# Attention-times-values: the last diagonal block of each query chunk moved from split float32r products to one whole fp32 matmul, with the buffers and semaphore counts that follow

A Trainium2 kernel in raw Bass, reviewed for correctness before it was run.

## The reference

~~~python
import numpy as np
import jax
import jax.numpy as jnp
def _softmax(x, axis=-1):
    return jax.nn.softmax(x, axis=axis)
def _gelu(x):
    return jax.nn.gelu(x, approximate=True)
def _silu(x):
    return jax.nn.silu(x)
def _sigmoid(x):
    return jax.nn.sigmoid(x)
def _layernorm(x, axis=-1, eps=1e-05):
    m = jnp.mean(x, axis=axis, keepdims=True)
    v = jnp.var(x, axis=axis, keepdims=True)
    return (x - m) / jnp.sqrt(v + eps)
def _scatter_add(tgt, idx, src, axis=0):
    return tgt.at[idx].add(src)
def _segment_sum(src, seg, n):
    return jax.ops.segment_sum(src, seg, n)
kernel_name = 'mk_adaln_d1_jaxref_r8_361d2b'
def setup_inputs(seed: int=0):
    np.random.seed(seed)
    _w = jnp.asarray
    def _L0_attn_setup():
        import jax, jax.numpy as jnp
        import numpy as np
        import math
        B, T, E = (2, 256, 256)
        G, QPG, D = (4, 4, 128)
        def sinusoidal_pe(t, d, dtype):
            pos = jnp.arange(t, dtype=jnp.float32)[:, None]
            i = jnp.arange(0, d, 2, dtype=jnp.float32)
            inv_freq = jnp.exp(-(jnp.log(10000.0) * i / d))
            ang = pos * inv_freq
            pe = jnp.zeros((t, d), dtype=jnp.float32)
            pe = pe.at[:, 0::2].set(jnp.sin(ang)).at[:, 1::2].set(jnp.cos(ang))
            return pe.astype(dtype)
        key = jax.random.key(seed)
        ks = jax.random.split(key, 6)
        s = lambda fan_in: 1.0 / math.sqrt(fan_in)
        return {'x': jax.random.normal(ks[0], (B, T, E), dtype=jnp.float32), 'wq': jax.random.uniform(ks[1], (E, G * QPG * D), jnp.float32, -s(E), s(E)), 'bq': jax.random.uniform(ks[2], (G * QPG * D,), jnp.float32, -s(E), s(E)), 'wkv': jax.random.uniform(ks[3], (E, 2 * G * D), jnp.float32, -s(E), s(E)), 'bkv': jax.random.uniform(ks[4], (2 * G * D,), jnp.float32, -s(E), s(E)), 'wo': jax.random.uniform(ks[5], (G * QPG * D, E), jnp.float32, -s(G * QPG * D), s(G * QPG * D))}
    _L0_attn_in = _L0_attn_setup()
    def _L0_ffn_setup():
        import jax, jax.numpy as jnp
        import numpy as np
        NUM_EXPERTS_PER_TOK = 2
        key = jax.random.key(seed)
        k1, k2, k3, k4 = jax.random.split(key, 4)
        B, S, D, O, E = (4, 256, 256, 256, 8)
        x = jax.random.normal(k1, (B, S, D), dtype=jnp.float32)
        gate_w = jax.random.normal(k2, (E, D), dtype=jnp.float32) * (1.0 / np.sqrt(D))
        expert_w = jax.random.normal(k3, (E, O, D), dtype=jnp.float32) * (1.0 / np.sqrt(D))
        expert_b = jax.random.normal(k4, (E, O), dtype=jnp.float32) * 0.01
        return {'x': x, 'gate_w': gate_w, 'expert_w': expert_w, 'expert_b': expert_b}
    _L0_ffn_in = _L0_ffn_setup()
    _L0_c = _w((lambda *s: np.random.randn(*s).astype(np.float32) * 0.05)(2, 256))
    _L0_wmod = _w((lambda *s: np.random.randn(*s).astype(np.float32) * 0.05)(256, 6 * 256) * 256 ** (-0.5))
    _d = {'L0_attn_x': _L0_attn_in['x'], 'L0_attn_wq': _L0_attn_in['wq'], 'L0_attn_bq': _L0_attn_in['bq'], 'L0_attn_wkv': _L0_attn_in['wkv'], 'L0_attn_bkv': _L0_attn_in['bkv'], 'L0_attn_wo': _L0_attn_in['wo'], 'L0_ffn_gate_w': _L0_ffn_in['gate_w'], 'L0_ffn_expert_w': _L0_ffn_in['expert_w'], 'L0_ffn_expert_b': _L0_ffn_in['expert_b'], 'L0_c': _L0_c, 'L0_wmod': _L0_wmod}
    _x0 = _d['L0_attn_x']
    _d['L0_attn_x'] = jax.random.normal(jax.random.fold_in(jax.random.key(seed), 1), (2, 1024, 256), dtype=_x0.dtype)
    del _x0
    return _d
def reference(L0_attn_x, L0_attn_wq, L0_attn_bq, L0_attn_wkv, L0_attn_bkv, L0_attn_wo, L0_ffn_gate_w, L0_ffn_expert_w, L0_ffn_expert_b, L0_c, L0_wmod):
    def _L0_attn_ref(x, wq, bq, wkv, bkv, wo):
        import jax, jax.numpy as jnp
        import numpy as np
        import math
        B, T, E = (2, 256, 256)
        G, QPG, D = (4, 4, 128)
        def sinusoidal_pe(t, d, dtype):
            pos = jnp.arange(t, dtype=jnp.float32)[:, None]
            i = jnp.arange(0, d, 2, dtype=jnp.float32)
            inv_freq = jnp.exp(-(jnp.log(10000.0) * i / d))
            ang = pos * inv_freq
            pe = jnp.zeros((t, d), dtype=jnp.float32)
            pe = pe.at[:, 0::2].set(jnp.sin(ang)).at[:, 1::2].set(jnp.cos(ang))
            return pe.astype(dtype)
        b, t, e = x.shape
        q = (x @ wq + bq).reshape(b, t, G, QPG, D).transpose(0, 2, 3, 1, 4)
        kv = (x @ wkv + bkv).reshape(b, t, G, 1, 2 * D).transpose(0, 2, 3, 1, 4)
        k, v = (kv[..., :D], kv[..., D:])
        pe = sinusoidal_pe(t, D, x.dtype)
        q = q + pe
        k = k + pe
        scores = jnp.einsum('bgqtd,bgksd->bgqts', q, k) / math.sqrt(D)
        causal = jnp.tril(jnp.ones((t, t), dtype=bool))
        scores = jnp.where(causal, scores, -jnp.inf)
        probs = jax.nn.softmax(scores, axis=-1)
        out = jnp.einsum('bgqts,bgksd->btgqd', probs, v).reshape(b, t, G * QPG * D)
        return out @ wo
    def _L0_ffn_ref(x, gate_w, expert_w, expert_b):
        import jax, jax.numpy as jnp
        import numpy as np
        NUM_EXPERTS_PER_TOK = 2
        B, S, D = x.shape
        xf = x.reshape(B * S, D)
        gate_logits = xf @ gate_w.T
        top_vals, top_idx = jax.lax.top_k(gate_logits, NUM_EXPERTS_PER_TOK)
        w = jax.nn.softmax(top_vals.astype(jnp.float32), axis=-1).astype(x.dtype)
        y_all = jnp.einsum('td,eod->teo', xf, expert_w) + expert_b[None, :, :]
        y_sel = jnp.take_along_axis(y_all, top_idx[:, :, None], axis=1)
        out = jnp.sum(y_sel * w[:, :, None], axis=1)
        return out.reshape(B, S, -1)
    x = L0_attn_x
    mod = (_silu(L0_c) @ L0_wmod).reshape(L0_c.shape[0], 6, 1, -1)
    sa, ca, ga, sb, cb, gb = (mod[:, 0], mod[:, 1], mod[:, 2], mod[:, 3], mod[:, 4], mod[:, 5])
    ga = (2 * (ga >= 0) - 1) * jnp.maximum(jnp.abs(ga), 0.25)
    gb = (2 * (gb >= 0) - 1) * jnp.maximum(jnp.abs(gb), 0.25)
    h = _layernorm(x, axis=-1) * (1 + ca) + sa
    x = x + ga * _L0_attn_ref(h, L0_attn_wq, L0_attn_bq, L0_attn_wkv, L0_attn_bkv, L0_attn_wo)
    h = _layernorm(x, axis=-1) * (1 + cb) + sb
    x = x + gb * _L0_ffn_ref(h, L0_ffn_gate_w, L0_ffn_expert_w, L0_ffn_expert_b)
    return x
_drawn_inputs = setup_inputs
def setup_inputs(seed=0):
    import zlib
    import numpy as np
    out = dict(_drawn_inputs(seed))
    spreads = {}
    factors = {'L0_attn_wq': 6.173,
     'L0_attn_bq': 8.0,
     'L0_attn_wkv': 3.393,
     'L0_attn_bkv': 5.693,
     'L0_attn_wo': 3.031,
     'L0_ffn_expert_b': 38.134}
    for name, (base, spread) in spreads.items():
        noise = np.random.default_rng([zlib.crc32(name.encode()), seed]).standard_normal(out[name].shape)
        drawn = base * np.exp(spread * noise) if base else spread * noise
        out[name] = jnp.asarray(drawn.astype(out[name].dtype))
    for name, factor in factors.items():
        out[name] = (out[name] * factor).astype(out[name].dtype)
    return out
~~~

## The kernel before

This version passed the check below.

Parts that the change does not touch are left out, as marked.

~~~python
from contextlib import ExitStack
import numpy as np
import concourse.bass as bass
from concourse import mybir
F32 = mybir.dt.float32
F32R = mybir.dt.float32r
U32 = mybir.dt.uint32
ALU = mybir.AluOpType
ACT = mybir.ActivationFunctionType
AXIS_X = mybir.AxisListType.X
P = 128
B, T, E = 2, 1024, 256
G, QPG, D = 4, 4, 128
HEADS = G * QPG
KE = E // P
NT = T // P
CH = 512
NC = T // CH
TPC = CH // P
EXPERTS, O = 8, 256
EPS = 1e-5
SCALE = float(1.0 / np.sqrt(np.float32(D)))
MASKED = -3.0e38
FREE = 2
MIX = [0, 2, 1, 3, 4, 5, 6, 7]
BANK_READ = [max(MIX.index(2 * i), MIX.index(2 * i + 1)) + 1 for i in range(EXPERTS // 2)]
SA, CA, GA, SB, CB, GB = range(6)
STEPS = [(c, j) for c in range(NC) for j in range((c + 1) * TPC)]
NS = len(STEPS)
PT = 3
LAG = 2
LAST_STEP = [max(q for q in range(NS) if STEPS[q][0] == c) for c in range(NC)]
KEYS_POOL = 4
SECOND_HIDDEN = [2, 5, 6, 7]
FIRST_KEYS = 3
SECOND_MODULATION = [1, 2, 6, 7]
FIRST_TURN = 2
PIECES = []
for _i in range(NT):
    _w = (_i + 1) * P
    if _w <= CH:
        PIECES.append((_i, 0, max(_w, 2 * P), True))
    else:
        _a = CH if _w - CH >= 2 * P else _w - 2 * P
        PIECES += [(_i, 0, _a, False), (_i, _a, _w - _a, True)]
assert len(PIECES) == NS
FIRST_PIECE = [next(q for q in range(NS) if PIECES[q][0] == i) for i in range(NT)]
def score_offset(i):
    w = (i + 1) * P
    return CH - PIECES[FIRST_PIECE[i]][2] if w > CH else 0
def prob_offset(i):
    return P * i * (i + 1) // 2
PROBS = prob_offset(NT)
def position_table():
    f = np.float32
    pos = np.arange(T, dtype=f)[:, None]
    i = np.arange(0, D, 2, dtype=f)
    inv_freq = np.exp(-(np.log(f(10000.0)) * i / f(D))).astype(f)
    ang = (pos * inv_freq).astype(f)
    pe = np.zeros((T, D), f)
    pe[:, 0::2] = np.sin(ang)
    pe[:, 1::2] = np.cos(ang)
    return np.ascontiguousarray(pe.T)
def adaln_block(nc, x, wq, bq, wkv, bkv, wo, gate_w, expert_w, expert_b, c_in, wmod, out):
    ctx = ExitStack()
    with ctx:
        def sem(name):
            return ctx.enter_context(nc.semaphore(name))
        top = [-(-nc.sbuf_base // 64) * 64]
        def at(name, shape, dt, offset):
            return nc.alloc_sbuf_tensor_at(name, shape, dt, offset=offset)
        def sb(name, shape, dt=F32):
            size = int(np.prod(shape[1:])) * 4
            offset = top[0]
            top[0] = -(-(offset + size) // 32) * 32
            assert top[0] <= nc.sbuf_usable_end, (name, top[0], nc.sbuf_usable_end)
            return at(name, shape, dt, offset)
        def here():
            return top[0]
        h_at = here()
        h_hi = sb("h_hi", [P, KE, B * T], F32R)
        h_lo = sb("h_lo", [P, KE, B * T], F32R)
        kv_at = here()
        k_hi = sb("k_hi", [P, G, T], F32R)
        k_lo = sb("k_lo", [P, G, T], F32R)
        v_hi = sb("v_hi", [P, NT, G, D], F32R)
        v_lo = sb("v_lo", [P, NT, G, D], F32R)
        acc_at = here()
        acc = sb("acc", [P, B * NT, E])
        p_at = here()
        probs = [sb(f"probs{i}", [P, PROBS]) for i in range(2)]
        pt_hi = sb("pt_hi", [P, PT, CH], F32R)
        pt_lo = sb("pt_lo", [P, PT, CH], F32R)
        pz_hi = sb("pz_hi", [P, 2 * P], F32R)
        pz_lo = sb("pz_lo", [P, 2 * P], F32R)
        q_at = here()
        q_hi, q_lo = zip(*[(sb(f"q_hi{i}", [P, T], F32R), sb(f"q_lo{i}", [P, T], F32R)) for i in range(2)])
        raw = sb("raw", [P, 2, CH])
        o_at = here()
        o_hi, o_lo = zip(*[(sb(f"o_hi{c}", [P, CH], F32R), sb(f"o_lo{c}", [P, CH], F32R)) for c in range(NC)])
        wq_raw = sb("wq_raw", [P, KE, D])
        wq_at = here()
        wq_hi = [sb(f"wq_hi{i}", [P, KE, D], F32R) for i in range(2)]
        wq_lo = [sb(f"wq_lo{i}", [P, KE, D], F32R) for i in range(2)]
        wo_raw = sb("wo_raw", [P, E])
        wo_hi = [sb(f"wo_hi{i}", [P, E], F32R) for i in range(2)]
        wo_lo = [sb(f"wo_lo{i}", [P, E], F32R) for i in range(2)]
        pos = sb("pos", [P, T])
        v_bias = sb("v_bias", [P, CH])
        ident = sb("ident", [P, P])
# ... lines 111 to 181 left out
        ps_s = ctx.enter_context(nc.psum_tensor("ps_s", [P, 2, T], F32))
        ps_t = ctx.enter_context(nc.psum_tensor("ps_t", [P, 2, CH], F32))
        ps_o = ctx.enter_context(nc.psum_tensor("ps_o", [P, CH], F32))
        ps_m = ctx.enter_context(nc.psum_tensor("ps_m", [P, CH], F32))
        def kv_bank(u):
            return ps_s[:, (u % 4) // 2, (u % 2) * CH:(u % 2 + 1) * CH]
        def raw_of(u):
            return raw[:, u % 2, :]
        x_in = [sem(f"x_in{i}") for i in range(NC + B - 1)]
# ... lines 191 to 239 left out
        def _(sp):
# ... lines 241 to 285 left out
            for i in range(2):
                sp.sem_inc(out_done[i], 16)
            with sp.Fori(0, B * NT // 2 - 1) as it:
                for par in range(2):
# ... lines 290 to 292 left out
            for i in range(2):
                sp.wait_ge(out_done[i], 16 * (B * NT // 2 + 1))
        @block.gpsimd
        def _(pool):
            pool.memset(ident[:, :], 0.0).then_inc(pool_step, 1)
            pool.memset(mask[:, :], 0.0).then_inc(pool_step, 1)
            pool.wait_ge(pool_step, 2)
            pool.affine_select(out=ident[:, :], in_=ident[:, :], compare_op=ALU.not_equal, fill=1.0, base=0,
                               pattern=[[-1, P]], channel_multiplier=1).then_inc(const_set, 1)
            pool.affine_select(out=mask[:, :], in_=mask[:, :], compare_op=ALU.is_ge, fill=MASKED, base=0,
                               pattern=[[-1, P]], channel_multiplier=1).then_inc(const_set, 1)
            pool.memset(ones_row[:, :], 1.0).then_inc(const_set, 1)
            pool.memset(neg_half[:, :], -0.5).then_inc(const_set, 1)
            pool.iota(iota8[:, :], pattern=[[1, EXPERTS]], base=0, channel_multiplier=0,
                      allow_small_or_imprecise_dtypes=True).then_inc(const_set, 1)
            for z in (pz_hi, pz_lo):
                pool.memset(z[:, :].bitcast(F32), 0.0).then_inc(const_set, 1)
            pool.wait_ge(const_set, 4)
            def inverse_deviations(lo, hi, count):
                pool.wait_ge(var_set, count)
                pool.tensor_tensor(rstd[:, lo:hi], var_eps[:, lo:hi], neg_half[:, lo:hi],
                                   ALU.pow).then_inc(rstd_set, 1)
            for c in range(NC):
                inverse_deviations(c * TPC, (c + 1) * TPC, c + 1)
            def cut_wkv(b):
                for i, (hi, lo) in enumerate(((wk_hi, wk_lo), (wv_hi, wv_lo))):
                    for k in range(KE):
                        pool.wait_ge(wkv_hi_set, 4 * b + 2 * i + k + 1)
                        pool.tensor_tensor(lo[:, k, :, :], wkv_raw[:, k, :, i, :], hi[:, k, :, :].bitcast(F32),
                                           ALU.subtract).then_inc(wkv_lo_set, 1)
            def clear_sums(b):
                pool.wait_ge(ht_mm[b], NC * KE)
                pool.memset(acc[:, b * NT:(b + 1) * NT, :], 0.0).then_inc(acc_zero, 1)
            def keys_lo():
                for u in range(KEYS_POOL):
                    c, g = divmod(u, G)
                    part = slice(c * CH, (c + 1) * CH)
                    pool.wait_ge(kv_hi, u + 1)
                    pool.tensor_tensor(k_lo[:, g, part], raw_of(u), k_hi[:, g, part].bitcast(F32),
                                       ALU.subtract).then_inc(k_cut, 1)
                pool.wait_ge(xn_set, NT)
                inverse_deviations(0, NT, NC + 1)
            def values_lo(b):
                for j in range(NT):
                    pool.wait_ge(kv_hi, 16 * b + G * NC + j + 1)
                    pool.tensor_tensor(v_lo[:, j, :, :].rearrange("p g d -> p (g d)"), raw_of(G * NC + j),
                                       v_hi[:, j, :, :].rearrange("p g d -> p (g d)").bitcast(F32),
                                       ALU.subtract).then_inc(v_cut, 1)
            def second_hidden_lo():
                for u in range(NC * KE):
                    c, k = divmod(u, KE)
                    part = slice(T + c * CH, T + (c + 1) * CH)
                    pool.wait_ge(ht_hi[1], u + 1)
                    pool.tensor_tensor(h_lo[:, k, part], h1_raw[:, u % 2, :], h_hi[:, k, part].bitcast(F32),
                                       ALU.subtract).then_inc(ht_lo[1], 1)
            def cut_wq(n, par):
                pool.wait_ge(wq_in, (n + 1) * 16)
                if not (isinstance(n, int) and n < 2):
                    pool.wait_ge(q_mm, n * NC - 2)
                pool.sem_inc(seen_pool, 1)
                pool.tensor_scalar(wq_hi[par][:, :, :], wq_raw[:, :, :], 1.0, 1.0, ALU.mult,
                                   ALU.mult).then_inc(wq_hi_set, 1)
                pool.wait_ge(wq_hi_set, n + 1)
                pool.tensor_tensor(wq_lo[par][:, :, :], wq_raw[:, :, :], wq_hi[par][:, :, :].bitcast(F32),
                                   ALU.subtract).then_inc(wq_cut, 1)
            def cut_wo(n, par):
                pool.wait_ge(wo_in, (n + 1) * 16)
                if not (isinstance(n, int) and n < 2):
                    pool.wait_ge(y_mm, n * 4 - 4)
                pool.sem_inc(seen_pool, 1)
                pool.tensor_scalar(wo_hi[par][:, :], wo_raw[:, :], 1.0, 1.0, ALU.mult,
                                   ALU.mult).then_inc(wo_hi_set, 1)
                pool.wait_ge(wo_hi_set, n + 1)
                pool.tensor_tensor(wo_lo[par][:, :], wo_raw[:, :], wo_hi[par][:, :].bitcast(F32),
                                   ALU.subtract).then_inc(wo_cut, 1)
            def queries_lo(n, par, c):
                part = slice(c * CH, (c + 1) * CH)
                pool.wait_ge(q_hi_set, n * NC + (c + 1))
                pool.tensor_tensor(q_lo[par][:, part], raw[:, c, :], q_hi[par][:, part].bitcast(F32),
                                   ALU.subtract).then_inc(q_lo_set, 1)
            def frame(n, l):
                par = l % 2
# ... lines 375 to 412 left out
            def hidden_lo(n, par):
                pool.wait_ge(h2_hi_set, n + 1)
                pool.tensor_tensor(h2_lo[par][:, :, :], h2[:, par, :, :], h2_hi[par][:, :, :].bitcast(F32),
                                   ALU.subtract).then_inc(h2_lo_set, 1)
            def finish(n, b, par, use):
                pool.wait_ge(out_done[par], use * 16 + 16)
# ... lines 419 to 460 left out
        def _(pe):
            def product(out_ap, a, b, start, stop):
                nc.tensor.matmul(out_ap, a[1], b[0], start=start, stop=False)
                nc.tensor.matmul(out_ap, a[0], b[1], start=False, stop=False)
                return nc.tensor.matmul(out_ap, a[0], b[0], start=False, stop=stop)
            pe.wait_ge(const_set, 4)
            pe.wait_ge(c_in_set, 16)
            nb = HEADS + G
# ... lines 469 to 482 left out
            def turn_normalised(u):
                c, k = divmod(u, KE)
                pe.wait_ge(xn_set, TPC * (c + 1))
                if u >= 2:
                    pe.wait_ge(ht_raw[0], u - 1)
# ... lines 488 to 491 left out
            def turn_second(u):
                c, k = divmod(u, KE)
                pe.wait_ge(xn1_set, TPC * (c + 1))
                if u == 0:
                    pe.wait_ge(q_raw, 4)
# ... lines 497 to 508 left out
            pe.wait_ge(small_in, 4 * 16)
            pe.transpose(ps_o[:, 0:nb], bias_rows[:, :], ident[0:nb, 0:nb])
            for k in range(KE):
                last = pe.transpose(ps_o[:, 64 + EXPERTS * k:64 + EXPERTS * (k + 1)],
                                    gate_rows[:, k * P:(k + 1) * P], ident[0:EXPERTS, 0:EXPERTS])
            last.then_inc(rows_t, 1)
            pe.matmul(ps_m[:, :], ones_row[0:1, :], vb_row[0:1, :], start=True, stop=True).then_inc(vb_mm, 1)
            def queries(n, par, b, c, bank=ps_m):
                pe.wait_ge(wq_cut, n + 1)
                tokens = slice(b * T + c * CH, b * T + (c + 1) * CH)
                for k in range(KE):
                    last = product(bank[:, :], (wq_hi[par][:, k, :], wq_lo[par][:, k, :]),
                                   (h_hi[:, k, tokens], h_lo[:, k, tokens]), k == 0, k == KE - 1)
                last.then_inc(q_mm, 1)
            def score_piece(n, par, g, q, first):
                i, c0, w, ends = PIECES[q]
                if i % TPC == 0 and q == FIRST_PIECE[i]:
                    pe.wait_ge(q_lo_set, n * NC + (i // TPC + 1))
                if q == FIRST_PIECE[i] and not (first and i < 2):
                    pe.wait_ge(exp_set, n * NT + (i - 1))
                rows = slice(i * P, (i + 1) * P)
                col = score_offset(i) + c0
                keys = slice(c0, c0 + w)
                last = product(ps_s[:, i % 2, col:col + w], (q_hi[par][:, rows], q_lo[par][:, rows]),
                               (k_hi[:, g, keys], k_lo[:, g, keys]), True, True)
                if ends:
                    last.then_inc(s_mm, 1)
            def turn_probs(n, par, q, first):
                c, j = STEPS[q]
                if j == 0:
                    pe.wait_ge(exp_set, n * NT + (c + 1) * TPC)
                if not (first and q < 2):
                    pe.wait_ge(pt_lo_set, n * NS + (q - 1))
                for i in range(max(j, c * TPC), (c + 1) * TPC):
                    p0 = prob_offset(i) + j * P
                    col = (i - c * TPC) * P
                    last = pe.transpose(ps_t[:, q % 2, col:col + P], probs[par][:, p0:p0 + P], ident[:, :])
                last.then_inc(t_mm, 1)
            def weigh_values(n, g, q, first):
                c, j = STEPS[q]
                pe.wait_ge(pt_lo_set, n * NS + (q + 1))
                if j == 0 and not (first and c == 0):
                    pe.wait_ge(o_lo_set, n * NC + c)
                v = (v_hi[:, j, g, :], v_lo[:, j, g, :])
                if q in LAST_STEP:
                    last = product(ps_o[:, CH - 2 * P:CH], v, (pz_hi[:, :], pz_lo[:, :]), False, True)
                else:
                    lo = (max(j, c * TPC) - c * TPC) * P
                    last = product(ps_o[:, lo:CH], v, (pt_hi[:, q % PT, lo:CH], pt_lo[:, q % PT, lo:CH]),
                                   j == 0, False)
                last.then_inc(pv_mm, 1)
            def project(n, par, c, pair):
                if pair == 0:
                    pe.wait_ge(o_lo_set, n * NC + (c + 1))
                    if c == 0:
                        pe.wait_ge(wo_cut, n + 1)
                for i in range(2):
                    rows = slice((2 * pair + i) * P, (2 * pair + i + 1) * P)
                    last = product(ps_m[:, i * E:(i + 1) * E], (o_hi[c][:, rows], o_lo[c][:, rows]),
                                   (wo_hi[par][:, :], wo_lo[par][:, :]), True, True)
                last.then_inc(y_mm, 1)
            def turn_weights(u):
                e2, k = divmod(u, KE)
                if u == 0:
                    pe.wait_ge(we_in, 16)
# ... lines 574 to 590 left out
            def turn_hidden(n, par, bank=None):
# ... lines 592 to 596 left out
                last.then_inc(h2_t, 1)
            def gate(n, par, bank=ps_o):
                pe.wait_ge(h2_set, n * KE + KE)
                if not (isinstance(n, int) and n < 2):
# ... lines 601 to 670 left out
            def keys(b, u):
# ... lines 672 to 678 left out
                if u >= 4:
                    pe.wait_ge(kv_raw, 16 * b + u - 3)
                tokens = slice(b * T + c * CH, b * T + (c + 1) * CH)
                for k in range(KE):
                    last = product(kv_bank(u), (wk_hi[:, k, g, :], wk_lo[:, k, g, :]),
                                   (h_hi[:, k, tokens], h_lo[:, k, tokens]), k == 0, k == KE - 1)
                last.then_inc(kv_mm, 1)
            def values(b, j):
                if j == 0:
                    pe.wait_ge(wkv_lo_set, 4 * (b + 1))
                if j >= 2:
                    pe.wait_ge(kv_raw, 16 * b + G * NC + j - 1)
                elif b == 0:
                    pe.wait_ge(ht_raw[0], NC * KE)
                else:
                    pe.wait_ge(pt_lo_set, NS * b * HEADS)
                s = b * T + j * P
                for k in range(KE):
                    w = [t[:, k, :, :].rearrange("p g d -> p (g d)") for t in (wv_hi, wv_lo)]
                    last = product(ps_t[:, j % 2, :], (h_hi[:, k, s:s + P], h_lo[:, k, s:s + P]), w,
                                   k == 0, k == KE - 1)
                last.then_inc(kv_mm, 1)
            for b in range(B):
                n0 = b * HEADS
                if b == 0:
                    for u in range(G * NC):
                        keys(0, u)
                        if u == G * NC // 2:
                            pe.wait_ge(vb_set, 1)
                            modulate(1)
                    pe.wait_ge(modt_set, 2)
                else:
                    for q in range(NS - LAG, NS):
                        weigh_values(n0 - 1, G - 1, q, False)
                    pe.wait_ge(y_add, n0 * 4 - 2)
                queries(n0, 0, b, 0)
                values(b, 0)
                if b > 0:
                    pe.wait_ge(o_lo_set, n0 * NC)
                queries(n0, 0, b, 1, ps_o)
                pe.wait_ge(q_raw, n0 * NC + 1)
                if b > 0:
# ... lines 721 to 727 left out
                for q in range(NS):
# ... lines 729 to 732 left out
                    if PIECES[q][3] and i == 5:
                        if b > 0:
                            pe.wait_ge(y_add, n0 * 4)
                        queries(n0 + 1, 1, b, 0)
                pe.wait_ge(v_cut, NT * (b + 1))
                pe.wait_ge(q_raw, n0 * NC + 2)
                frame(n0, 0, b)
# ... lines 740 to 748 left out
            def mix_bias(n, par):
                pe.wait_ge(coef_t_set, n + 1)
                pe.matmul(ps_m[:, 0:O], coef_t[:, par, :], ebias[:, :], start=True, stop=True).then_inc(yb_mm, 1)
            def experts(n, par, e2):
                if e2 == 0:
# ... lines 754 to 795 left out
        def _(act):
            def keep_hi(dst, src, scale=1.0):
                return nc.scalar.activation(dst, src, ACT.Copy, scale=scale)
            act.dma_start(wmod_sb[:, :, 0:2 * E].rearrange("p k (m e) -> p k m e", e=E),
# ... lines 800 to 807 left out
            def cut_weights(b, i, halves=range(KE)):
                act.wait_ge(wkv_in, 16 * (b + 1))
                for k in halves:
                    keep_hi((wk_hi, wv_hi)[i][:, k, :, :], wkv_raw[:, k, :, i, :]).then_inc(wkv_hi_set, 1)
            def hidden(b, u):
                c, k = divmod(u, KE)
                src = ps_t[:, u % 2, :] if b == 0 else ps_m[:, :]
                mid = (raw, h1_raw)[b][:, u % 2, :]
                act.wait_ge(ht_mm[b], u + 1)
# ... lines 817 to 820 left out
                act.wait_ge(ht_raw[b], u + 1)
                keep_hi(h_hi[:, k, b * T + c * CH:b * T + (c + 1) * CH], mid).then_inc(ht_hi[b], 1)
            def normalise_second(first_tile):
                act.wait_ge(shift_set, 1)
# ... lines 825 to 831 left out
                hidden(0, u)
            cut_weights(0, 1)
            def exponentials(n, par, i):
                w = (i + 1) * P
                act.wait_ge(max_set, n * NT + (i + 1))
                col = score_offset(i)
                nc.scalar.activation(probs[par][:, prob_offset(i):prob_offset(i) + w], ps_s[:, i % 2, col:col + w],
                                     ACT.Exp, bias=neg_max[:, par, i:i + 1],
                                     accum_out=sums[:, par, i:i + 1]).then_inc(exp_set, 1)
            def probs_hi(n, q, first):
                c, j = STEPS[q]
                act.wait_ge(t_mm, n * NS + (q + 1))
                if not (first and q < PT):
                    act.wait_ge(pv_mm, n * NS + (q - PT + 1))
                lo = (max(j, c * TPC) - c * TPC) * P
                dst = pz_hi[:, P:2 * P] if q in LAST_STEP else pt_hi[:, q % PT, lo:CH]
                keep_hi(dst, ps_t[:, q % 2, lo:CH]).then_inc(pt_hi_set, 1)
            def output_hi(n, c, first):
                act.wait_ge(pv_mm, n * NS + (LAST_STEP[c] + 1))
                if not first:
                    act.wait_ge(y_mm, n * 4 + (2 * c - 2))
                keep_hi(o_hi[c][:, :], ps_o[:, :]).then_inc(o_hi_set, 1)
            def queries_hi(n, par, c):
                act.wait_ge(q_raw, n * NC + (c + 1))
                keep_hi(q_hi[par][:, c * CH:(c + 1) * CH], raw[:, c, :]).then_inc(q_hi_set, 1)
            def frame(n, l, b):
                par = l % 2
                prev, nxt, nxt2 = l > 0, l + 1 < HEADS, l + 2 < HEADS
                first = isinstance(n, int) and n == 0
                turning = b + 1 < B and l + 1 == HEADS
                for q in range(NS):
                    if turning and q == 0:
                        act.wait_ge(t_mm, n * NS)
                        cut_weights(1, 0, (0,))
                    if q == 1 and prev:
                        output_hi(n - 1, 1, isinstance(n, int) and n == 1)
                    probs_hi(n, q, first)
                    if q == LAST_STEP[0] + LAG:
                        output_hi(n, 0, first)
                    if q == (1 if turning else 0):
                        if turning:
                            cut_weights(1, 0, (1,))
# ... lines 874 to 882 left out
                    if b + 1 == B and l + 1 == HEADS:
                        if FIRST_TURN <= q < FIRST_TURN + EXPERTS // 2 * KE:
                            weights_hi(q - FIRST_TURN)
                        if q == 10:
                            hidden2(0, 0, 0, kv_bank(1))
                    if first and q in SECOND_HIDDEN:
                        hidden(1, SECOND_HIDDEN.index(q))
                    if first and q + 1 == NS:
                        act.wait_ge(ht_lo[1], NC * KE)
                    if turning:
                        if q == 2:
                            cut_weights(1, 1)
                        if FIRST_KEYS < q <= FIRST_KEYS + G * NC:
                            upper(1, q - FIRST_KEYS - 1)
            def upper(b, u):
                act.wait_ge(kv_raw, 16 * b + u + 1)
                if u < G * NC:
                    c, g = divmod(u, G)
                    scale = SCALE
                    if b == 0 and u < KEYS_POOL:
                        keep_hi(raw_of(u), raw_of(u), SCALE).then_inc(k_scaled, 1)
                        act.wait_ge(k_scaled, u + 1)
                        scale = 1.0
                    keep_hi(k_hi[:, g, c * CH:(c + 1) * CH], raw_of(u), scale).then_inc(kv_hi, 1)
                else:
                    keep_hi(v_hi[:, u - G * NC, :, :].rearrange("p g d -> p (g d)"), raw_of(u)).then_inc(kv_hi, 1)
            def hidden2(n, b, par, bank=None):
                if bank is None:
                    bank = ps_t[:, par, :]
                act.wait_ge(h2_t, n + 1)
                for k in range(KE):
                    nc.scalar.activation(h2[:, par, k, :], bank[:, k * P:(k + 1) * P], ACT.Identity,
                                         scale=modt[:, 3, k, b:b + 1], bias=modt[:, 2, k, b:b + 1]).then_inc(h2_set, 1)
                act.wait_ge(h2_set, n * KE + KE)
                act.wait_ge(moe_mm, (n + 1) * 4)
                keep_hi(h2_hi[par][:, :, :], h2[:, par, :, :]).then_inc(h2_hi_set, 1)
            def read_logits(n, par, bank=ps_o):
                act.wait_ge(gate_mm, n + 1)
                nc.scalar.activation(logits[:, par, :], bank[:, 0:EXPERTS], ACT.Copy).then_inc(logits_set, 1)
            def gap_exponential(n, par):
                act.wait_ge(gap_set, n + 1)
# ... lines 924 to 930 left out
            def weights_hi(u):
                e2, k = divmod(u, KE)
                act.wait_ge(we_t, u + 1)
                keep_hi(we_hi[:, k, 2 * e2:2 * e2 + 2, :].rearrange("p x o -> p (x o)"),
                        kv_bank(2 + u % 2)).then_inc(we_hi_set, 1)
            for b in range(B):
# ... lines 937 to 990 left out
        def _(dve):
# ... lines 992 to 999 left out
            nc.vector.tensor_tensor(flat_c, flat_c, sig_tmp[:, 2, :], ALU.mult).then_inc(silu_set, 1)
            def row_stats(b, lo, hi):
                for i in range(lo, hi):
                    nc.vector.bn_stats(stats[:, i, :], xs[:, b * NT + i, :]).then_inc(ln_step, 1)
            def deviations(b, lo, hi):
                for i in range(lo, hi):
                    dve.wait_ge(ln_step, b * NT + i + 1)
                    nc.vector.bn_aggr(mv[:, i, :], stats[:, i, :]).then_inc(agg_step, 1)
                dve.wait_ge(agg_step, b * NT + hi)
                nc.vector.tensor_scalar(var_eps[:, lo:hi], mv[:, lo:hi, 1], EPS, None, ALU.add).then_inc(var_set, 1)
            def modulation_columns(pair):
                dve.wait_ge(modt_mm, pair + 1)
# ... lines 1012 to 1020 left out
            for c in range(NC):
                dve.wait_ge(rstd_set, c + 1)
                for i in range(c * TPC, (c + 1) * TPC):
                    nc.vector.tensor_scalar(xs[:, i, :], xs[:, i, :], mv[:, i, 0:1], rstd[:, i:i + 1],
                                            ALU.subtract, ALU.mult).then_inc(xn_set, 1)
                if c == 0:
                    modulation_columns(0)
            for u in range(NC * KE):
# ... lines 1029 to 1031 left out
                nc.vector.tensor_tensor(h_lo[:, k, part], raw[:, u % 2, :], h_hi[:, k, part].bitcast(F32),
                                        ALU.subtract).then_inc(ht_lo[0], 1)
            dve.wait_ge(rows_t, 1)
            nc.vector.tensor_copy(qk_bias[:, :], ps_o[:, 0:HEADS + G])
# ... lines 1036 to 1039 left out
            def kv_raw_part(b, u):
# ... lines 1041 to 1044 left out
                elif u >= G * NC + NC:
                    dve.wait_ge(v_cut, NT * b + u - G * NC - 1)
                elif b == 0:
                    dve.wait_ge(ht_lo[0], NC * KE)
# ... lines 1049 to 1051 left out
                if u < G * NC:
                    c, g = divmod(u, G)
                    last = nc.vector.scalar_tensor_tensor(raw_of(u), kv_bank(u),
                                                          qk_bias[:, HEADS + g:HEADS + g + 1],
                                                          pos[:, c * CH:(c + 1) * CH], ALU.add, ALU.add)
                else:
                    last = nc.vector.tensor_tensor(raw_of(u), ps_t[:, u % 2, :], v_bias[:, :], ALU.add)
                last.then_inc(kv_raw, 1)
            def second_shift():
# ... lines 1061 to 1063 left out
            def keys_lo(b, u):
                c, g = divmod(u, G)
                part = slice(c * CH, (c + 1) * CH)
                if b == 0 and u == KEYS_POOL:
                    dve.wait_ge(k_cut, KEYS_POOL)
                dve.wait_ge(kv_hi, 16 * b + u + 1)
                nc.vector.scalar_tensor_tensor(k_lo[:, g, part], raw_of(u), SCALE, k_hi[:, g, part].bitcast(F32),
                                               ALU.mult, ALU.subtract).then_inc(k_cut, 1)
            def mask_tile(n, i):
                col = score_offset(i) + i * P
                own = ps_s[:, i % 2, col:col + P]
                dve.wait_ge(s_mm, n * NT + (i + 1))
                nc.vector.tensor_tensor(own, own, mask[:, :], ALU.add).then_inc(masked, 1)
            def maxima(n, par, i):
                w = (i + 1) * P
                col = score_offset(i)
                dve.wait_ge(masked, n * NT + (i + 1))
                nc.vector.tensor_reduce(neg_max[:, par, i:i + 1], ps_s[:, i % 2, col:col + w], AXIS_X, ALU.max,
                                        negate=True).then_inc(max_set, 1)
            def probs_lo(n, q):
                c, j = STEPS[q]
                dve.wait_ge(pt_hi_set, n * NS + (q + 1))
                lo = (max(j, c * TPC) - c * TPC) * P
                hi_t, lo_t = [(z[:, P:2 * P] if q in LAST_STEP else t[:, q % PT, lo:CH])
                              for z, t in ((pz_hi, pt_hi), (pz_lo, pt_lo))]
                nc.vector.tensor_tensor(lo_t, ps_t[:, q % 2, lo:CH], hi_t.bitcast(F32),
                                        ALU.subtract).then_inc(pt_lo_set, 1)
            def output_lo(n, c):
                dve.wait_ge(o_hi_set, n * NC + (c + 1))
                nc.vector.tensor_tensor(o_lo[c][:, :], ps_o[:, :], o_hi[c][:, :].bitcast(F32),
                                        ALU.subtract).then_inc(o_lo_set, 1)
            def queries_raw(n, g, b, c, r, after=None, bank=ps_m):
                head = r + g * QPG
                bias = qk_bias[:, head:head + 1] if isinstance(head, int) else qk_bias[:, bass.ds(head, 1)]
                if after:
                    dve.wait_ge(*after)
                else:
                    dve.wait_ge(q_lo_set, n * NC + (c - 1))
                dve.wait_ge(q_mm, n * NC + (c + 1))
                nc.vector.scalar_tensor_tensor(raw[:, c, :], bank[:, :], bias, pos[:, c * CH:(c + 1) * CH],
                                               ALU.add, ALU.add).then_inc(q_raw, 1)
            def queries_lo(n, par, c):
                part = slice(c * CH, (c + 1) * CH)
                dve.wait_ge(q_hi_set, n * NC + (c + 1))
                nc.vector.tensor_tensor(q_lo[par][:, part], raw[:, c, :], q_hi[par][:, part].bitcast(F32),
                                        ALU.subtract).then_inc(q_lo_set, 1)
            def sum_inverse(n, par, c):
                part = slice(c * TPC, (c + 1) * TPC)
                dve.wait_ge(exp_set, n * NT + (c + 1) * TPC)
                nc.vector.reciprocal(rsum[:, par, part], sums[:, par, part]).then_inc(rsum_set, 1)
            def add_projection(n, par, b, c, pair):
# ... lines 1115 to 1117 left out
                for i in range(2):
                    tile = c * TPC + 2 * pair + i
                    row = acc[:, b * NT + tile, :]
                    last = nc.vector.scalar_tensor_tensor(row, ps_m[:, i * E:(i + 1) * E],
# ... lines 1122 to 1197 left out
            def weights_lo(u):
                e2, k = divmod(u, KE)
                dve.wait_ge(we_hi_set, u + 1)
                hi, lo = [t[:, k, 2 * e2:2 * e2 + 2, :].rearrange("p x o -> p (x o)") for t in (we_hi, we_lo)]
                nc.vector.tensor_tensor(lo, kv_bank(2 + u % 2), hi.bitcast(F32), ALU.subtract).then_inc(we_lo_set, 1)
            def modulation_part(b, i):
                g = (ps_m[:, :], kv_bank(0))[b]
# ... lines 1205 to 1231 left out
            def normalise(n, par):
# ... lines 1233 to 1235 left out
                nc.vector.tensor_scalar(xn2[:, par, :], row(n), mv2[:, par, 0:1], rs2[:, par, :],
                                        ALU.subtract, ALU.mult).then_inc(xn2_set, 1)
            for b in range(B):
                n0 = b * HEADS
# ... lines 1240 to 1288 left out
            def choose(n, par):
# ... lines 1290 to 1293 left out
                nc.vector.tensor_scalar(gap[:, par, :], top_v[:, par, 1:2], top_v[:, par, 0:1], None,
                                        ALU.subtract).then_inc(gap_set, 1)
                nc.vector.max_index(top_i[:, par, :], top_v[:, par, :], logits[:, par, :]).then_inc(gate_step, 1)
                dve.wait_ge(gate_step, n * 7 + 2)
# ... lines 1298 to 1354 left out
_INS = ['L0_attn_x', 'L0_attn_wq', 'L0_attn_bq', 'L0_attn_wkv', 'L0_attn_bkv', 'L0_attn_wo', 'L0_ffn_gate_w',
        'L0_ffn_expert_w', 'L0_ffn_expert_b', 'L0_c', 'L0_wmod']
_OUTS = [((B, T, E), 'float32')]
def kernel(**inputs):
# ... lines 1359 to 1364 left out
    for name in _INS:
        a = _np.ascontiguousarray(inputs[name])
        arrays[f"in_{name}_dram"] = a
        args.append(nc.dram_tensor(f"in_{name}_dram", a.shape, _mybir.dt.from_np(a.dtype), kind="ExternalInput").ap())
    for i, (shape, dtype) in enumerate(_OUTS):
        dt = _mybir.dt.from_np(_np.dtype(dtype))
        args.append(nc.dram_tensor(f"out_{i}_dram", shape, dt, kind="ExternalOutput").ap())
# ... lines 1372 to 1375 left out
~~~

## The change

The last key tile of each 512-query chunk touches only 128 query columns. The old code padded it with zeros to 256 columns and ran three float32r products. The new code keeps that block of probabilities and its value tile unsplit in `pt_whole` and `v_whole`, and issues one fp32 matmul over 128 columns. This drops the zero-padded buffers, the low halves of value tile 7, and two low-part subtractions per head. `pt_lo_set` therefore counts `CUTS` = 10 per head instead of `NS` = 12, and the waits are rewritten through `cuts_before`.

~~~diff
--- before.py
+++ after.py
@@ -29,8 +29,9 @@
 NS = len(STEPS)
 PT = 3
 LAG = 2
 LAST_STEP = [max(q for q in range(NS) if STEPS[q][0] == c) for c in range(NC)]
+CUTS = NS - NC
 KEYS_POOL = 4
 SECOND_HIDDEN = [2, 5, 6, 7]
 FIRST_KEYS = 3
 SECOND_MODULATION = [1, 2, 6, 7]
@@ -50,8 +51,10 @@
     return CH - PIECES[FIRST_PIECE[i]][2] if w > CH else 0
 def prob_offset(i):
     return P * i * (i + 1) // 2
 PROBS = prob_offset(NT)
+def cuts_before(q):
+    return q - sum(s < q for s in LAST_STEP)
 def position_table():
     f = np.float32
     pos = np.arange(T, dtype=f)[:, None]
     i = np.arange(0, D, 2, dtype=f)
@@ -82,18 +85,18 @@
         h_lo = sb("h_lo", [P, KE, B * T], F32R)
         kv_at = here()
         k_hi = sb("k_hi", [P, G, T], F32R)
         k_lo = sb("k_lo", [P, G, T], F32R)
-        v_hi = sb("v_hi", [P, NT, G, D], F32R)
-        v_lo = sb("v_lo", [P, NT, G, D], F32R)
+        v_hi = sb("v_hi", [P, NT - 1, G, D], F32R)
+        v_lo = sb("v_lo", [P, NT - 1, G, D], F32R)
+        v_whole = sb("v_whole", [P, NC, G, D])
         acc_at = here()
         acc = sb("acc", [P, B * NT, E])
         p_at = here()
         probs = [sb(f"probs{i}", [P, PROBS]) for i in range(2)]
         pt_hi = sb("pt_hi", [P, PT, CH], F32R)
         pt_lo = sb("pt_lo", [P, PT, CH], F32R)
-        pz_hi = sb("pz_hi", [P, 2 * P], F32R)
-        pz_lo = sb("pz_lo", [P, 2 * P], F32R)
+        pt_whole = sb("pt_whole", [P, P])
         q_at = here()
         q_hi, q_lo = zip(*[(sb(f"q_hi{i}", [P, T], F32R), sb(f"q_lo{i}", [P, T], F32R)) for i in range(2)])
         raw = sb("raw", [P, 2, CH])
         o_at = here()
@@ -304,10 +307,8 @@
             pool.memset(ones_row[:, :], 1.0).then_inc(const_set, 1)
             pool.memset(neg_half[:, :], -0.5).then_inc(const_set, 1)
             pool.iota(iota8[:, :], pattern=[[1, EXPERTS]], base=0, channel_multiplier=0,
                       allow_small_or_imprecise_dtypes=True).then_inc(const_set, 1)
-            for z in (pz_hi, pz_lo):
-                pool.memset(z[:, :].bitcast(F32), 0.0).then_inc(const_set, 1)
             pool.wait_ge(const_set, 4)
             def inverse_deviations(lo, hi, count):
                 pool.wait_ge(var_set, count)
                 pool.tensor_tensor(rstd[:, lo:hi], var_eps[:, lo:hi], neg_half[:, lo:hi],
@@ -334,8 +335,11 @@
                 inverse_deviations(0, NT, NC + 1)
             def values_lo(b):
                 for j in range(NT):
                     pool.wait_ge(kv_hi, 16 * b + G * NC + j + 1)
+                    if j + 1 == NT:
+                        pool.sem_inc(v_cut, 1)
+                        continue
                     pool.tensor_tensor(v_lo[:, j, :, :].rearrange("p g d -> p (g d)"), raw_of(G * NC + j),
                                        v_hi[:, j, :, :].rearrange("p g d -> p (g d)").bitcast(F32),
                                        ALU.subtract).then_inc(v_cut, 1)
             def second_hidden_lo():
@@ -536,27 +540,30 @@
             def turn_probs(n, par, q, first):
                 c, j = STEPS[q]
                 if j == 0:
                     pe.wait_ge(exp_set, n * NT + (c + 1) * TPC)
-                if not (first and q < 2):
-                    pe.wait_ge(pt_lo_set, n * NS + (q - 1))
+                if (q - 2) % NS in LAST_STEP and not (first and q < 2):
+                    pe.wait_ge(pt_hi_set, n * NS + (q - 1))
+                elif not (first and q < 2):
+                    pe.wait_ge(pt_lo_set, n * CUTS + cuts_before(q - 1))
                 for i in range(max(j, c * TPC), (c + 1) * TPC):
                     p0 = prob_offset(i) + j * P
                     col = (i - c * TPC) * P
                     last = pe.transpose(ps_t[:, q % 2, col:col + P], probs[par][:, p0:p0 + P], ident[:, :])
                 last.then_inc(t_mm, 1)
             def weigh_values(n, g, q, first):
                 c, j = STEPS[q]
-                pe.wait_ge(pt_lo_set, n * NS + (q + 1))
                 if j == 0 and not (first and c == 0):
                     pe.wait_ge(o_lo_set, n * NC + c)
-                v = (v_hi[:, j, g, :], v_lo[:, j, g, :])
                 if q in LAST_STEP:
-                    last = product(ps_o[:, CH - 2 * P:CH], v, (pz_hi[:, :], pz_lo[:, :]), False, True)
+                    pe.wait_ge(pt_hi_set, n * NS + (q + 1))
+                    last = nc.tensor.matmul(ps_o[:, CH - P:CH], v_whole[:, c, g, :], pt_whole[:, :],
+                                            start=False, stop=True)
                 else:
+                    pe.wait_ge(pt_lo_set, n * CUTS + cuts_before(q + 1))
                     lo = (max(j, c * TPC) - c * TPC) * P
-                    last = product(ps_o[:, lo:CH], v, (pt_hi[:, q % PT, lo:CH], pt_lo[:, q % PT, lo:CH]),
-                                   j == 0, False)
+                    last = product(ps_o[:, lo:CH], (v_hi[:, j, g, :], v_lo[:, j, g, :]),
+                                   (pt_hi[:, q % PT, lo:CH], pt_lo[:, q % PT, lo:CH]), j == 0, False)
                 last.then_inc(pv_mm, 1)
             def project(n, par, c, pair):
                 if pair == 0:
                     pe.wait_ge(o_lo_set, n * NC + (c + 1))
@@ -690,9 +697,10 @@
                     pe.wait_ge(kv_raw, 16 * b + G * NC + j - 1)
                 elif b == 0:
                     pe.wait_ge(ht_raw[0], NC * KE)
                 else:
-                    pe.wait_ge(pt_lo_set, NS * b * HEADS)
+                    pe.wait_ge(pt_lo_set, CUTS * b * HEADS)
+                    pe.wait_ge(pt_hi_set, NS * b * HEADS)
                 s = b * T + j * P
                 for k in range(KE):
                     w = [t[:, k, :, :].rearrange("p g d -> p (g d)") for t in (wv_hi, wv_lo)]
                     last = product(ps_t[:, j % 2, :], (h_hi[:, k, s:s + P], h_lo[:, k, s:s + P]), w,
@@ -843,9 +851,9 @@
                 act.wait_ge(t_mm, n * NS + (q + 1))
                 if not (first and q < PT):
                     act.wait_ge(pv_mm, n * NS + (q - PT + 1))
                 lo = (max(j, c * TPC) - c * TPC) * P
-                dst = pz_hi[:, P:2 * P] if q in LAST_STEP else pt_hi[:, q % PT, lo:CH]
+                dst = pt_whole[:, :] if q in LAST_STEP else pt_hi[:, q % PT, lo:CH]
                 keep_hi(dst, ps_t[:, q % 2, lo:CH]).then_inc(pt_hi_set, 1)
             def output_hi(n, c, first):
                 act.wait_ge(pv_mm, n * NS + (LAST_STEP[c] + 1))
                 if not first:
@@ -904,9 +912,14 @@
                         act.wait_ge(k_scaled, u + 1)
                         scale = 1.0
                     keep_hi(k_hi[:, g, c * CH:(c + 1) * CH], raw_of(u), scale).then_inc(kv_hi, 1)
                 else:
-                    keep_hi(v_hi[:, u - G * NC, :, :].rearrange("p g d -> p (g d)"), raw_of(u)).then_inc(kv_hi, 1)
+                    j = u - G * NC
+                    if j + 1 < NT:
+                        last = keep_hi(v_hi[:, j, :, :].rearrange("p g d -> p (g d)"), raw_of(u))
+                    if j % TPC + 1 == TPC:
+                        last = keep_hi(v_whole[:, j // TPC, :, :].rearrange("p g d -> p (g d)"), raw_of(u))
+                    last.then_inc(kv_hi, 1)
             def hidden2(n, b, par, bank=None):
                 if bank is None:
                     bank = ps_t[:, par, :]
                 act.wait_ge(h2_t, n + 1)
@@ -1081,14 +1094,14 @@
                 nc.vector.tensor_reduce(neg_max[:, par, i:i + 1], ps_s[:, i % 2, col:col + w], AXIS_X, ALU.max,
                                         negate=True).then_inc(max_set, 1)
             def probs_lo(n, q):
                 c, j = STEPS[q]
+                if q in LAST_STEP:
+                    return
                 dve.wait_ge(pt_hi_set, n * NS + (q + 1))
                 lo = (max(j, c * TPC) - c * TPC) * P
-                hi_t, lo_t = [(z[:, P:2 * P] if q in LAST_STEP else t[:, q % PT, lo:CH])
-                              for z, t in ((pz_hi, pt_hi), (pz_lo, pt_lo))]
-                nc.vector.tensor_tensor(lo_t, ps_t[:, q % 2, lo:CH], hi_t.bitcast(F32),
-                                        ALU.subtract).then_inc(pt_lo_set, 1)
+                nc.vector.tensor_tensor(pt_lo[:, q % PT, lo:CH], ps_t[:, q % 2, lo:CH],
+                                        pt_hi[:, q % PT, lo:CH].bitcast(F32), ALU.subtract).then_inc(pt_lo_set, 1)
             def output_lo(n, c):
                 dve.wait_ge(o_hi_set, n * NC + (c + 1))
                 nc.vector.tensor_tensor(o_lo[c][:, :], ps_o[:, :], o_hi[c][:, :].bitcast(F32),
                                         ALU.subtract).then_inc(o_lo_set, 1)
~~~

## The check

The check is the build for the chip, then a run in the instruction-level simulator with its race detector on. The run must end, and the outputs must be finite and agree with the reference within bounds. The ways it can end:

A. it passes
B. a data race: two accesses to the same memory (SBUF, PSUM or DRAM) that nothing orders, a PSUM bank conflict among them
C. a semaphore race: a wait that different increments can meet, or an increment or clear that is not ordered with a wait and can change what the wait sees
D. deadlock or hang: instructions wait on each other for ever, whether the build finds the cycle, the simulator stops, or the run times out
E. NaN or inf turns up in an output or on the way
F. wrong values: finite, but they differ from the reference by more than the check allows
G. a read of memory that was never written or still holds another tile's data, or an access out of bounds
H. the build refuses the kernel: no space, an operand or instruction that the hardware rules do not allow, or a check of the builder such as low-precision accumulation
I. the chip stops the program with an error

## The review, before the run

Constants: NS = 12, `LAST_STEP` = [3, 11], `CUTS` = 10. The cut steps of a head are 0, 1, 2, 4…10, so step 10 is the tenth cut.

**PSUM `ps_t`, the riskiest place.** PE transposes step q into bank q%2. ACT reads that bank in `probs_hi`, and DVE reads it in `probs_lo` unless q is a last step. Reuse by step q needs every reader of step q-2 to be finished. The rewritten wait is `pe.wait_ge(pt_lo_set, n * CUTS + cuts_before(q - 1))`, with a `pt_hi_set` wait when step q-2 is a last step.

- q=2,3,4 give 1,2,3, which are steps 0,1,2. Correct.
- q=5 waits `pt_hi_set` ≥ 12n+4, which is step 3. Correct.
- q=6…11 give 4…9, which are steps 4…9. Correct.
- q=1: (-1)%12 = 11, so it waits `pt_hi_set` ≥ 12n, the previous head's step 11. Correct.
- q=0: (-2)%12 = 10 is not a last step, so the else branch runs. `cuts_before(-1)` = -1 - 0 = -1, and the wait is 10n-1.

The bank at q=0 was last used by step 10 of head n-1, whose cut brings the count to 10n. The wait is one short. The old `n * NS + (q - 1)` gave 12n-1, which did include step 10, because step 11 still counted as a cut. The helper does not remove step 11 when its argument goes negative. The value 10n-1 is what `turn_probs(n-1, 11)` already waited for, so this wait adds nothing.

At a head boundary PE may therefore write all 512 columns of `ps_t[:, 0, :]` while DVE still reads columns 256:512 of it in `probs_lo(n-1, 10)`. ACT's `probs_hi(n-1, 10)` is not covered either.

Possible rescues:
- The `exp_set` wait at j=0 covers only score tiles 0–3 of head n, which come earlier in the frame.
- `weigh_values` for step 10 does wait for 10n. It protects the transposes only if it precedes them in slot 0. ACT's frame runs `probs_hi(n, q, first)` before `output_hi(n, 0, first)` at q = 5, which suggests PE transposes first and weighs second.
- A hidden score or query wait might imply DVE progress by accident. Nothing shown does so.

The first head of a batch is safe. For b = 1 the tail `weigh_values` calls and the two waits in `values` precede it. The fault recurs at the other head boundaries.

**`pt_whole`.** One buffer, written at steps 3 and 11. ACT's `pv_mm` wait of q-PT+1 covers the previous reader: step 11 waits through step 8, and the next head's step 3 waits through its step 0. PE reads after `pt_hi_set` ≥ 12n+q+1. Safe.

**`v_whole`, `v_hi`, `v_lo`.** Tiles 3 and 7 map to rows 0 and 1. Tile 3 keeps its split form for chunk 1. Tile 7 is read only by a last step, so NT-1 rows suffice. For tile 3, two ACT copies share one increment on the later copy, which relies on in-order completion within the engine.

**`v_cut`.** Still eight per batch. The `sem_inc` for tile 7 can fire while Pool's cut of tile 6 is in flight. The visible waits, at most 8b+6 and 8(b+1), are not harmed. A hidden wait for 8b+7 would be.

**`const_set`.** The total falls from 7 to 5. Both visible waits ask for 4.

**Space and aliasing.** The kv region keeps its size: 4096 bytes fewer in the split tiles, 4096 more in `v_whole`. The probability region shrinks by 1536 bytes, and later offsets follow from `here()`. No space problem is visible.

**Matmul legality and numerics.** The fp32 operands match in type, 128 columns fit a bank, and `start=False` accumulates on columns opened at j=0. The columns CH-P:CH match lo = 384. Precision does not suffer.

Least trusted: the q = 0 wait in `turn_probs`.

A 0.17, B 0.66, C 0.03, D 0.06, E 0.01, F 0.02, G 0.02, H 0.02, I 0.01.

Forecast: B.

## The result

The version failed with a data race.

~~~text
PsumBankConflict: PSUM bank conflict (core 0): PE WRITE(ps_t) and the earlier Activation READ(ps_t) both use PSUM bank 4, partitions 0-31, and nothing orders them: the earlier instruction is Activation instruction #85 and engine PE is only synchronized with Activation instructions through #84. Two engines may not access one 2048-byte PSUM bank within the same 32-partition quadrant at the same time, reads included and whether or not their bytes overlap (here partitions 0-127 on Activation and 0-127 on PE): the bank is one single-ported RAM per partition and the hardware does not arbitrate. On trn2 the NEFF runs to completion and NRT reports TRAINIUM_NC_ERROR_TYPE_PSUM_COLLISION (NRT_EXEC_COMPLETED_WITH_ERR, code 1004), a colliding read can return corrupted data and a colliding Activation or DVE write is mostly dropped; measured for every pairing of a PE write, an Activation read or write and a DVE read or write in one block, clean across quadrants and across banks. Order the two with a semaphore wait, or put them on different banks. (neuron-cc's scheduler fences such pairs, in a pass concourse does not run; Tile serializes the accesses to each PSUM bank.)
Prior Instruction I-5753 : ACT Activation wait:S[pv_mm]>=8 out=[dt.float32r@pt_hi_59_set+768:[[1536, 128], [1, 256]]] in=[dt.float32@ps_t_set+256:[[1024, 128], [1, 256]], 0, 1, 0] func=ActivationFunctionType.Copy  update:S[pt_hi_set]++1
Current Instruction I-1612 :  PE Matmult wait:S[pt_lo_set]>=R[PE_tmp_1609] out=[dt.float32@ps_t_set:[[1024, 128], [1, 128]]] in=[dt.float32@ident_83_set:[[128, 128], [1, 128]], dt.float32@probs1_58_set:[[4608, 128], [1, 128]]] start_tensor_calc=True stop_tensor_calc=True is_transpose=True tile_size=(128, 128) tile_position=(0, 0) 
~~~

## The repair

A later version passed the same check. Against the failing version:

~~~diff
--- before.py
+++ after.py
@@ -538,19 +538,19 @@
                 if ends:
                     last.then_inc(s_mm, 1)
             def turn_probs(n, par, q, first):
                 c, j = STEPS[q]
                 if j == 0:
                     pe.wait_ge(exp_set, n * NT + (c + 1) * TPC)
                 if (q - 2) % NS in LAST_STEP and not (first and q < 2):
                     pe.wait_ge(pt_hi_set, n * NS + (q - 1))
                 elif not (first and q < 2):
-                    pe.wait_ge(pt_lo_set, n * CUTS + cuts_before(q - 1))
+                    pe.wait_ge(pt_lo_set, n * CUTS + cuts_before(max(q - 1, 0)))
                 for i in range(max(j, c * TPC), (c + 1) * TPC):
                     p0 = prob_offset(i) + j * P
                     col = (i - c * TPC) * P
                     last = pe.transpose(ps_t[:, q % 2, col:col + P], probs[par][:, p0:p0 + P], ident[:, :])
                 last.then_inc(t_mm, 1)
             def weigh_values(n, g, q, first):
                 c, j = STEPS[q]
                 if j == 0 and not (first and c == 0):
                     pe.wait_ge(o_lo_set, n * NC + c)
~~~

## Why

The fault is the wait for step 0 of a head in `turn_probs`: `pe.wait_ge(pt_lo_set, n * CUTS + cuts_before(q - 1))`. At q = 0, `(q - 2) % NS` is 10, which is not in `LAST_STEP` = [3, 11], so this branch runs. `cuts_before(-1)` is `q - sum(s < q for s in LAST_STEP)` = -1 - 0 = -1, and the wait becomes 10n - 1.

The two steps before step 0 are steps 11 and 10 of head n-1. Step 11 no longer makes a cut, so the cut of step 10 is number 10n. A wait for 10n - 1 ends with the cut of step 9. The old form, `n * NS + (q - 1)` = 12n - 1, did include step 10. The helper removes last steps only at non-negative positions, so for a negative argument it still subtracts a cut that does not exist.

The message fits by count:
- The Activation writes `pt_hi` at +768 = 1·512 + 256, so q % PT = 1 and lo = 256. Its source starts at column 256 of bank half 0, so q is even. Only q = 10 (c = 1, j = 6) has all three.
- Its `pv_mm` wait is 8 = 12n + q - 2, so n = 0. This is `probs_hi` for head 0, step 10.
- The PE transpose reads `probs1` from its first column and writes `ps_t` from its first column. That is i = 0, j = 0 of an odd head, so step 0 of head 1. By the code its wait is 10·1 - 1 = 9; the register's value is not printed.

Nine cuts of head 0 are steps 0, 1, 2 and 4 to 9. DVE's cut of step 9 waited for ACT's copy of step 9, but nothing tells PE of the copy of step 10. That fits PE being synchronised only through #84 while the reader is #85. The `exp_set` wait at j = 0 did not close the gap, and no `weigh_values` wait for cut 10 can have come first on PE. By the same arithmetic DVE's `probs_lo` read for step 10 was unordered too; the tool named only the ACT pair.

The repair changes one expression, `cuts_before(max(q - 1, 0))`. At q = 0 it gives 10n, which is the cut of step 10. That DVE instruction itself waited on `pt_hi_set` for the same step, so one wait orders PE after both readers. This restores the missing order and does not merely silence the check. At q = 1 the other branch runs, and for q ≥ 2 the clamp changes nothing.

The clamp is exact here because position -1 is step 11, which has no cut. For a position further back it would not be exact: it would ask for more cuts than precede that position.

The other parts of the change (`v_whole`, `pt_whole`, the fp32 matmul, the `sem_inc` on `v_cut`, the two waits in `values`) have no part in the fault. They stand unchanged in the version that passed.

Not settled: which ACT instruction #84 is, and whether the outputs of the failing run would have been wrong.

## On a chip

It can do harm on a chip: the Trainium skill's PSUM page says a TensorE write and a ScalarE read in one bank and quadrant at once raise a collision error (status 1004) and colliding reads mostly return wrong data. By the code, step 0 also transposes into columns 256:512, the very columns step 10's readers use, so a late reader could take the next head's probabilities. Whether the accesses would really overlap in time on a chip is not shown.

## The review in hindsight

The review was right, and the deciding step was evaluating the helper outside its natural range: "`cuts_before(-1)` = -1 - 0 = -1, and the wait is 10n-1", set against step 10's cut at 10n. It also said why the old count had been enough and noted that `turn_probs(n-1, 11)` already waited for the same value.

It led with DVE's `probs_lo` read and gave ACT's `probs_hi(n-1, 10)` one sentence, while the tool named the ACT read. Both follow from the same short wait.

The weak point was the order of transposing and weighing inside PE's slot 0. It was guessed from the order of ACT's frame ("which suggests PE transposes first and weighs second"). A wait for 10n in `weigh_values` placed first would have hidden the fault. The tool message later bore out the part that mattered: no wait for step 10's cut came first, since PE was not synchronised with step 10's read.

## What to carry to other kernels

When some steps stop incrementing a semaphore, every wait written as "steps so far" needs recounting, above all where the index reaches back across a loop boundary and goes negative. Evaluate the counting helper at its first positions by hand, and name the step whose increment each wait really ends on. For a PSUM bank that is reused, check that this increment comes after the last read on every engine, because a wait one short can leave a bank conflict whether or not the bytes overlap.
